# A change to a kernel

A Trainium2 kernel in raw Bass. Each change is traced through the code before it is run; then its result is given, and at the end why.

## The inputs

The reference program's inputs, by name, type and shape:

~~~text
x: float32 [32, 512, 512]
ctx_1024: float32 [32, 512, 512]
L0_ffn_w1: float32 [2048, 512]
L0_ffn_b1: float32 [2048]
L0_ffn_w2: float32 [512, 2048]
L0_ffn_b2: float32 [512]
~~~

## The kernel

This version passes the check below. Parts that the changes do not touch are left out, as marked.

~~~python
from contextlib import ExitStack
import concourse.bass as bass
from concourse import mybir
ALU = mybir.AluOpType
ACT = mybir.ActivationFunctionType
AX = mybir.AxisListType
F32 = mybir.dt.float32
BF16 = mybir.dt.bfloat16
P = 128
BANK = 512
DECAY = 0.9
LN_EPS = 1e-5
Q_EPS = 1e-8
ROUND_POS = 2.0 ** 23
# ... lines 15 to 22 stand in the diff
    eng.wait_ge(sem, count)
def build(nc, x, ctx_in, w1, b1, w2, b2, out):
    NB, S, D = x.shape
    F = w1.shape[0]
    NI = S // P
    KD = D // P
# ... lines 29 to 34 stand in the diff
    out_rows = out.rearrange("b (i p) d -> b p i d", p=P)
    w1_rows = w1.rearrange("(c p) d -> p c d", p=P)
# ... lines 37 to 42 stand in the diff
            return es.enter_context(nc.sbuf_tensor(name, shape, dt))
        def sem(name):
            return es.enter_context(nc.semaphore(name))
        xq = sb("xq", [P, NB * KD * S], BF16)
        arena = xq[:, :].bitcast(F32)
        o = NF * D + NF * D // 2
        rs = [arena[:, o + n * ROW:o + (n + 1) * ROW].rearrange("p (i d) -> p i d", i=NI) for n in range(2)]
        o += 2 * ROW
        ct = [arena[:, o + n * ROW:o + (n + 1) * ROW].rearrange("p (i d) -> p i d", i=NI) for n in range(XS)]
        o += XS * ROW
        xt = [arena[:, o + n * ROW:o + (n + 1) * ROW].rearrange("p (i d) -> p i d", i=NI) for n in range(XS)]
        assert o + XS * ROW == NB * KD * S // 2
        w1T = sb("w1T", [P, KD, F], BF16)
        w2T = sb("w2T", [P, NF, D], BF16)
        ident = sb("ident", [P, P])
        ident_b = sb("ident_b", [P, P], BF16)
        ones = sb("ones", [P, P])
        diag = sb("diag", [P, P])
# ... lines 61 to 71 stand in the diff
        rstd2 = sb("rstd2", [P, NU])
        zrow = sb("zrow", [P, NU])
        qa = zrow
        qb = sb("qb", [P, NU])
        round_any = sb("round_any", [P, 1])
        wmax = [sb("wmax1", [P, NF]), sb("wmax2", [P, KD])]
        sw = [sb("sw1", [P, NF]), sb("sw2", [P, KD])]
        isw = [sb("isw1", [P, NF]), sb("isw2", [P, KD])]
        brow = sb("brow", [NF, P])
# ... lines 81 to 87 stand in the diff
        is2 = sb("is2", [P, 1])
        cmax = sb("cmax", [P, 6])
        cs1 = sb("cs1", [P, NF])
        bq1 = sb("bq1", [P, NF])
        hm = sb("hm", [P, 3, NF])
        hs = sb("hs", [P, NF])
        hb = sb("hb", [P, NF])
        cs2 = sb("cs2", [P, KD])
        bq2 = sb("bq2", [P, KD])
        cs2_bc = sb("cs2_bc", [P, D])
        bq2_bc = sb("bq2_bc", [P, D])
# ... lines 99 to 109 stand in the diff
        decays, impulse = xt[XS - 1][:, 0, :], xt[XS - 1][:, 1, :]
        ps = es.enter_context(nc.psum_tensor("ps", [P, 8, BANK], F32))
        consts_ready = sem("consts_ready")
        gp_step = sem("gp_step")
        ln1_step = sem("ln1_step")
        ln2_step = sem("ln2_step")
        dve_step = sem("dve_step")
        x_loaded = [sem(f"x_loaded{n}") for n in range(XS)]
        ctx_loaded = [sem(f"ctx_loaded{n}") for n in range(XS)]
        ctx_squared = sem("ctx_squared")
        scan_ready = sem("scan_ready")
        scan_scaled = sem("scan_scaled")
        stats1_in = sem("stats1_in")
        stats1_ready = sem("stats1_ready")
        prod_done = sem("prod_done")
        x2_done = sem("x2_done")
        stats2_in = sem("stats2_in")
        stats2_ready = sem("stats2_ready")
        x2_stored = [sem(f"x2_stored{n}") for n in range(XS)]
# ... lines 129 to 135 stand in the diff
        b_turned = sem("b_turned")
        b_kept = sem("b_kept")
        diag_ready = sem("diag_ready")
        spread_ready = sem("spread_ready")
        q_scales = sem("q_scales")
        x2_loaded = [sem(f"x2_loaded{n}") for n in range(2)]
        x_scaled = sem("x_scaled")
        x_int = sem("x_int")
        x_turned = sem("x_turned")
        xq_kept = sem("xq_kept")
        hid_ready = sem("hid_ready")
        hid_maxed = sem("hid_maxed")
        h_scales = sem("h_scales")
        h_ready = sem("h_ready")
        h_scaled = sem("h_scaled")
        h_int = sem("h_int")
        acc_ready = sem("acc_ready")
# ... lines 153 to 168 stand in the diff
            for b in range(2):
                step(b, b, 0)
            with eng.Fori(1, NB // 2) as g:
                for n in range(2):
                    step(g * 2 + n, n, g)
        def singles(eng, step, straight=1):
            for b in range(straight):
                step(b)
            with eng.Fori(straight, NB) as b:
# ... lines 178 to 183 stand in the diff
        def _(sp):
            def store_x2(j, n):
                sp.wait_ge(x2_done, (j + 1) * NI)
                sp.dma_start(x2_dram[bass.ds(j, 1)].rearrange("b p m -> (b p) m"),
                             xt[n].rearrange("p i d -> p (i d)")).then_inc(x2_stored[n], 16)
            def phase_a(j, n, g):
                if isinstance(j, int) and j == XS - 1:
                    sp.wait_ge(dve_step, 1)
                if not is_first(j, XS):
                    sp.wait_ge(x2_stored[n], g * 16)
# ... lines 194 to 204 stand in the diff
            batches(sp, phase_a)
            store_x2(NB - 2, XS - 2)
# ... lines 207 to 235 stand in the diff
            gp.memset(half[:, :], 0.5)
            gp.memset(per_row[:, :], 1.0 / D)
            gp.memset(eps[:, :], LN_EPS)
            gp.memset(ones[:, :], 1.0)
            gp.memset(decays, DECAY)
            gp.memset(neg_half[:, :], -0.5)
            gp.memset(impulse, 0.0)
            gp.memset(ident[:, :], 0.0)
            gp.memset(ident_b[:, :], 0.0).then_inc(gp_step, 1)
            gp.wait_ge(gp_step, 1)
            for m, w in ((impulse, S), (ident[:, :], P), (ident_b[:, :], P)):
# ... lines 247 to 308 stand in the diff
                act.wait_ge(stats1_ready, j + 1)
                for i in range(NI):
# ... lines 311 to 342 stand in the diff
                    act.wait_ge(q_scales, 1)
                for i in range(NI):
# ... lines 345 to 362 stand in the diff
            chained = [0]
            def link(ins):
                chained[0] += 1
                ins.then_inc(dve_step, 1)
                dve.wait_ge(dve_step, chained[0])
            dve.wait_ge(consts_ready, 1)
            link(dve.tensor_tensor_scan(decay_mat, decays, impulse, 0.0, ALU.mult, ALU.add))
            def weights(w):
                rows = (NF, KD)[w]
                dve.wait_ge(w_loaded[w], 16)
                link(dve.tensor_reduce(wmax[w][:, :], w_stage[w].rearrange("p (c d) -> p c d", c=rows), AX.X, ALU.max,
# ... lines 374 to 380 stand in the diff
                    dve.scalar_tensor_tensor(rs[n % 2][:, i, :], xt[n][:, i, :], mean1[:, n, i:i + 1], rs[n % 2][:, i, :],
                                             ALU.subtract, ALU.mult).then_inc(prod_done, 1)
                def stats(i):
                    dve.wait_ge(x2_done, j * NI + i + 1)
                    return dve.bn_stats(st2[:, n, i, :], xt[n][:, i, :])
                def add(i):
# ... lines 387 to 392 stand in the diff
                add(0)
                dve.wait_ge(prod_done, j * NI + 2)
                product(3)
                add(1)
                dve.wait_ge(prod_done, j * NI + 3)
                stats(0)
                add(2)
                dve.wait_ge(prod_done, j * NI + 4)
                stats(1)
                add(3)
                stats(2)
                stats(3).then_inc(stats2_in, 1)
            def phase_a(j, n, g):
                dve.wait_ge(x_loaded[n], (g + 1) * 16)
# ... lines 407 to 418 stand in the diff
                link(dve.tensor_reduce(cmax[:, 1:2], ps[:, 4, 0:P], AX.X, ALU.max))
            def round_bias(b, cs, bq):
                w = b.shape[1]
                t = [rb[:, k, 0:w] for k in range(10)]
                link(dve.reciprocal(t[0], cs))
                link(dve.tensor_tensor(t[1], b, t[0], ALU.mult))
                link(dve.tensor_scalar(t[2], t[1], -ROUND_POS, ROUND_POS, ALU.max, ALU.min))
                link(dve.tensor_scalar(t[3], t[2], 0.0, ROUND_POS, ALU.max, ALU.add))
                link(dve.tensor_scalar(t[4], t[3], ROUND_POS, None, ALU.subtract))
                link(dve.tensor_scalar(t[5], t[2], 0.0, ROUND_POS, ALU.min, ALU.subtract))
                link(dve.tensor_scalar(t[6], t[5], ROUND_POS, None, ALU.add))
                link(dve.tensor_tensor(t[7], t[1], t[2], ALU.subtract))
# ... lines 431 to 437 stand in the diff
            link(dve.tensor_scalar(s1[:, :], cmax[:, 1:2], Q_EPS, 1.0 / 255.0, ALU.max, ALU.mult))
            link(dve.reciprocal(is1[:, :], s1[:, :]))
            link(dve.tensor_scalar(qa[:, :], rstd2[:, :], is1[:, 0:1], None, ALU.mult))
            dve.scalar_tensor_tensor(qb[:, :], mean2[:, :], -1.0, qa[:, :], ALU.mult, ALU.mult).then_inc(q_scales, 1)
            link(dve.tensor_scalar(cs1[:, :], sw[0][:, :], s1[:, 0:1], None, ALU.mult))
# ... lines 443 to 452 stand in the diff
                dve.tensor_scalar(qi[n], x2t[n], ROUND_POS, ROUND_POS, ALU.add, ALU.subtract).then_inc(x_int, 1)
                if not is_first(b):
# ... lines 455 to 461 stand in the diff
            link(dve.tensor_reduce(cmax[:, 2:3], hm[:, 2, :], AX.X, ALU.max))
            link(dve.tensor_scalar(cmax[:, 3:4], cmax[:, 2:3], 0.0, None, ALU.max))
            over_partitions(cmax[:, 3:4], 2)
            link(dve.tensor_scalar(s2[:, :], cmax[:, 1:2], Q_EPS, 1.0 / 255.0, ALU.max, ALU.mult))
            link(dve.reciprocal(is2[:, :], s2[:, :]))
            dve.tensor_scalar(hs[:, :], cs1[:, :], is2[:, 0:1], None, ALU.mult)
            dve.tensor_scalar(hb[:, :], bq1[:, :], is2[:, 0:1], None, ALU.mult).then_inc(h_scales, 1)
            link(dve.tensor_scalar(cs2[:, :], sw[1][:, :], s2[:, 0:1], None, ALU.mult))
            round_bias(b2c[:, :], cs2[:, :], bq2[:, :])
            for k in range(KD):
                dve.tensor_scalar(diag_cs[:, k * P:(k + 1) * P], ident[:, :], cs2[:, k:k + 1], None, ALU.mult)
                last = dve.tensor_scalar(diag_bq[:, k * P:(k + 1) * P], ident[:, :], bq2[:, k:k + 1], None, ALU.mult)
            last.then_inc(diag_ready, 1)
            dve.wait_ge(spread_ready, 3)
# ... lines 476 to 517 stand in the diff
                pe.wait_ge(ctx_squared, j + 1)
                if is_first(j):
                    pe.wait_ge(dve_step, 1)
                for i in range(NI):
                    wait_count(pe, scan_scaled, (j - 1) * NI + i + 1)
                    for k in range(i + 1):
# ... lines 524 to 531 stand in the diff
                pe.matmul(ps[:, 4, 0:P], ones[:, :], diag[:, :], start=True, stop=True).then_inc(spread_ready, 1)
            spread(1)
            def first_product(bank, b, f):
                for k in range(KD):
# ... lines 536 to 547 stand in the diff
                for k in range(KD):
                    for i in range(NI):
                        last = pe.transpose(tp_banks(n)[:, k * S + i * P:k * S + (i + 1) * P], qi[n][:, i, k * P:(k + 1) * P], ident_b[:, :])
# ... lines 551 to 599 stand in the diff
    import concourse.bacc as _bacc
    from concourse import mybir as _mybir
    from concourse.bass_utils import run_bass_kernel_spmd as _run
    nc = _bacc.Bacc("TRN2", target_bir_lowering=False, num_devices=1)
    arrays, args = {}, []
    for name in _INS:
        a = _np.ascontiguousarray(inputs[name])
        arrays[f"in_{name}_dram"] = a
        args.append(nc.dram_tensor(f"in_{name}_dram", a.shape, _mybir.dt.from_np(a.dtype), kind="ExternalInput").ap())
    shape = arrays["in_x_dram"].shape
    args.append(nc.dram_tensor("out_0_dram", shape, _mybir.dt.float32, kind="ExternalOutput").ap())
# ... lines 611 to 613 left out
~~~

## The check

Each version is built for the chip and then run in the instruction-level simulator with its race detector on. The run must end, and the outputs must be finite and agree with the reference within bounds. A version can fail by a data race, a semaphore race, a deadlock, NaN or inf, wrong values, a read of memory that it has not written, or a refusal by the build. The simulator fills memory that was never written with NaN and refuses most reads of bytes that still belong to an earlier tile.

## Change 1, to the kernel above

~~~diff
--- before.py
+++ after.py
@@ -15,8 +15,10 @@
 ROUND_ANY = 1.5 * 2.0 ** 23
 XS = 4
 HQ = 8
-OT = 2
-HV = 4
+HV = 2
+HB = 4
+KEPT = 4
+AHEAD = 2
 def wait_count(eng, sem, count):
     if isinstance(count, int) and count <= 0:
         return
@@ -29,6 +31,15 @@
     NF = F // P
     NU = NB * NI
     ROW = NI * D
+    NP2 = NF // 2
+    NC = NF - 2 * KEPT
+    def spread_over(n, k):
+        return [(q + 1) * k // n > q * k // n for q in range(n)]
+    kept_b = spread_over(NP2, KEPT)
+    order_b = [(NC // 2 + sum(kept_b[:q])) if kept_b[q] else q - sum(kept_b[:q]) for q in range(NP2)]
+    kept_c = spread_over(NF, 2 * KEPT)
+    order_c = [(NC + sum(kept_c[:q])) if kept_c[q] else q - sum(kept_c[:q]) for q in range(NF)]
+    place_c = {f: q for q, f in enumerate(order_c)}
     assert D == BANK and S == BANK and NI == KD == 4 and NF % HQ == 0 and NB % XS == 0
     x_rows = x.rearrange("b (i p) d -> b p i d", p=P)
     ctx_rows = ctx_in.rearrange("b (i p) d -> b p i d", p=P)
@@ -37,6 +48,7 @@
     w2_rows = w2.rearrange("(k p) f -> p k f", p=P)
     b1_rows = b1.rearrange("(c p) -> c p", p=P)
     b2_rows = b2.rearrange("(k p) -> k p", p=P)
+    h_dram = nc.dram_tensor("hidden_scratch", [NB, KEPT, P, 2 * S], F32, kind="Internal").ap()
     x2_dram = nc.dram_tensor("x2_scratch", [NB, P, ROW], F32, kind="Internal").ap()
     with ExitStack() as es:
         def sb(name, shape, dt=F32):
@@ -61,11 +73,12 @@
         st1 = sb("st1", [P, XS, NI, 6])
         st2 = sb("st2", [P, XS, NI, 6])
         rowmax = sb("rowmax", [P, XS, NI])
-        pw = sb("pw", [P, 2, 10, NI])
-        half = sb("half", [P, NI])
-        neg_half = sb("neg_half", [P, NI])
-        per_row = sb("per_row", [P, NI])
-        eps = sb("eps", [P, NI])
+        pw1 = sb("pw1", [P, 8, NI])
+        pw2 = sb("pw2", [P, 10, XS * NI])
+        half = sb("half", [P, XS * NI])
+        neg_half = sb("neg_half", [P, XS * NI])
+        per_row = sb("per_row", [P, XS * NI])
+        eps = sb("eps", [P, XS * NI])
         mean1 = sb("mean1", [P, XS, NI])
         rstd1 = sb("rstd1", [P, XS, NI])
         mean2 = sb("mean2", [P, NU])
@@ -81,7 +94,7 @@
         brow2 = sb("brow2", [KD, P])
         b1c = sb("b1c", [P, NF])
         b2c = sb("b2c", [P, KD])
-        rb = sb("rb", [P, 10, NF])
+        rb = pw2
         s1 = sb("s1", [P, 1])
         is1 = sb("is1", [P, 1])
         s2 = sb("s2", [P, 1])
@@ -99,11 +112,14 @@
         work = sb("work", [P, 4 * ROW + 2 * D])
         x2t = [work[:, n * ROW:(n + 1) * ROW].rearrange("p (i d) -> p i d", i=NI) for n in range(2)]
         qi = [work[:, (4 + n) * ROW // 2:(5 + n) * ROW // 2].bitcast(BF16).rearrange("p (i d) -> p i d", i=NI) for n in range(2)]
-        hv = work[:, 2 * ROW:2 * ROW + HV * S].rearrange("p (n t) -> p n t", n=HV)
+        hkeep = [work[:, 3 * ROW + n * 2 * S:3 * ROW + (n + 1) * 2 * S].rearrange("p (n t) -> p n t", n=2) for n in range(2)]
+        hmax = work[:, 4 * ROW:4 * ROW + NB * NF]
+        x2c = work[:, 0:ROW].rearrange("p (i d) -> p i d", i=NI)
+        hload = [work[:, ROW + n * 2 * S:ROW + (n + 1) * 2 * S].rearrange("p (n t) -> p n t", n=2) for n in range(2)]
+        ot = work[:, 2 * ROW:3 * ROW].rearrange("p (i d) -> p i d", i=NI)
         hq = work[:, 3 * ROW:3 * ROW + HQ * S // 2].bitcast(BF16).rearrange("p (n t) -> p n t", n=HQ)
-        ot = work[:, 4 * ROW:4 * ROW + OT * D].rearrange("p (i d) -> p i d", i=OT)
+        hv = work[:, 4 * ROW:4 * ROW + HV * S].rearrange("p (n t) -> p n t", n=HV)
         decay_mat = work[:, 4 * ROW:4 * ROW + S]
-        hmax = work[:, 4 * ROW + S:4 * ROW + S + NB * NF]
         diag_cs, diag_bq = ot[:, 0, :], ot[:, 1, :]
         w_stage = [arena[:, 0:NF * D], work[:, 0:4 * ROW]]
         w_int_rows = arena[:, NF * D:NF * D + NF * D // 2].bitcast(BF16)
@@ -129,7 +145,6 @@
         w_loaded = [sem(f"w_loaded{n}") for n in range(2)]
         b_loaded = sem("b_loaded")
         w_scale = sem("w_scale")
-        w_shifted = sem("w_shifted")
         w_int = sem("w_int")
         w_turned = sem("w_turned")
         w_kept = sem("w_kept")
@@ -153,16 +168,20 @@
         acc_read = sem("acc_read")
         out_scales = sem("out_scales")
         hq_used = sem("hq_used")
-        x2c_loaded = [sem(f"x2c_loaded{n}") for n in range(2)]
+        h_copied = sem("h_copied")
+        h_stored = [sem(f"h_stored{n}") for n in range(2)]
+        h_loaded = [sem(f"h_loaded{n}") for n in range(2)]
+        x2c_loaded = sem("x2c_loaded")
         bias_added = sem("bias_added")
         out_ready = sem("out_ready")
-        out_stored = [sem(f"out_stored{n}") for n in range(2)]
+        out_stored = sem("out_stored")
         NG = NB // XS
+        STRAIGHT = AHEAD * XS
         block = es.enter_context(nc.Block())
         def batches(eng, step):
-            for j in range(XS):
-                step(j, j, 0)
-            with eng.Fori(1, NG) as g:
+            for j in range(STRAIGHT):
+                step(j, j % XS, j // XS)
+            with eng.Fori(AHEAD, NG) as g:
                 for n in range(XS):
                     step(g * XS + n, n, g)
         def pairs(eng, step):
@@ -178,6 +197,9 @@
                 step(b)
         def is_first(j, n=1):
             return isinstance(j, int) and j < n
+        def weight_pieces(j):
+            at = {2: (0, 0), 3: (0, 2), 5: (1, 0), 6: (1, 2)}.get(j) if isinstance(j, int) else None
+            return [(at[0], at[1]), (at[0], at[1] + 1)] if at else []
         def tp_banks(n):
             return ps[:, 4 + 2 * n:6 + 2 * n, :].rearrange("p n e -> p (n e)").bitcast(BF16)
         @block.sync
@@ -194,11 +216,12 @@
                 sp.dma_start(xt[n], x_rows[bass.ds(j, 1)].rearrange("b p i d -> (b p) i d")).then_inc(x_loaded[n], 16)
                 wait_count(sp, scan_ready, (j - XS + 1) * NI)
                 sp.dma_start(ct[n], ctx_rows[bass.ds(j, 1)].rearrange("b p i d -> (b p) i d")).then_inc(ctx_loaded[n], 16)
-                if is_first(j) :
+                if isinstance(j, int) and j == 1:
+                    sp.dma_start(w_stage[0].rearrange("p (c d) -> p c d", c=NF), w1_rows).then_inc(w_loaded[0], 16)
+                if isinstance(j, int) and j == 2:
                     sp.dma_start(brow[:, :], b1_rows).then_inc(b_loaded, 16)
                     sp.dma_start(brow2[:, :], b2_rows).then_inc(b_loaded, 16)
-                    sp.dma_start(w_stage[0].rearrange("p (c d) -> p c d", c=NF), w1_rows).then_inc(w_loaded[0], 16)
-                if isinstance(j, int) and j == 1:
+                if isinstance(j, int) and j == 4:
                     sp.dma_start(w_stage[1].rearrange("p (k f) -> p k f", k=KD), w2_rows).then_inc(w_loaded[1], 16)
                 if not is_first(j, 2):
                     store_x2(j - 2, (n - 2) % XS)
@@ -207,29 +230,53 @@
             store_x2(NB - 1, XS - 1)
             for n in range(XS):
                 sp.wait_ge(x2_stored[n], 16 * NG)
-            def load_x2(b, n, loaded):
-                sp.dma_start(x2t[n].rearrange("p i d -> p (i d)"),
-                             x2_dram[bass.ds(b, 1)].rearrange("b p m -> (b p) m")).then_inc(loaded[n], 16)
+            def store_kept(b, k):
+                sp.wait_ge(h_copied, b * KEPT + k + 1)
+                sp.dma_start(h_dram[bass.ds(b, 1), k].rearrange("b p m -> (b p) m"),
+                             hkeep[k % 2].rearrange("p n t -> p (n t)")).then_inc(h_stored[k % 2], 16)
             def phase_b(b, n, g):
                 if is_first(b):
                     sp.wait_ge(w_turned, 16)
+                if not is_first(b, 2):
+                    for k in range(KEPT // 2):
+                        store_kept(b - 2, k)
                 wait_count(sp, x_int, b - 1)
-                load_x2(b, n, x2_loaded)
+                sp.dma_start(x2t[n].rearrange("p i d -> p (i d)"),
+                             x2_dram[bass.ds(b, 1)].rearrange("b p m -> (b p) m")).then_inc(x2_loaded[n], 16)
+                if not is_first(b, 2):
+                    for k in range(KEPT // 2, KEPT):
+                        store_kept(b - 2, k)
             pairs(sp, phase_b)
-            sp.wait_ge(x_int, NB)
-            def store_out(b, n):
+            for b in (NB - 2, NB - 1):
+                for k in range(KEPT):
+                    store_kept(b, k)
+            for n in range(2):
+                sp.wait_ge(h_stored[n], 16 * NB * KEPT // 2)
+            def load_kept(b, k):
+                if k >= 2:
+                    sp.wait_ge(h_scaled, b * NF + place_c[NC + 2 * (k - 2) + 1] + 1)
+                else:
+                    wait_count(sp, h_scaled, (b - 1) * NF + place_c[NC + 2 * (k - 2 + KEPT) + 1] + 1)
+                sp.dma_start(hload[k % 2].rearrange("p n t -> p (n t)"),
+                             h_dram[bass.ds(b, 1), k].rearrange("b p m -> (b p) m")).then_inc(h_loaded[k % 2], 16)
+            def store_out(b):
                 sp.wait_ge(out_ready, (b + 1) * NI)
-                sp.dma_start(out_rows[bass.ds(b, 1)].rearrange("b p i d -> (b p) i d"), x2t[n]).then_inc(out_stored[n], 16)
-            def phase_c(b, n, g):
-                if not is_first(b, 2):
-                    sp.wait_ge(out_stored[n], g * 16)
-                load_x2(b, n, x2c_loaded)
+                sp.dma_start(out_rows[bass.ds(b, 1)].rearrange("b p i d -> (b p) i d"), x2c).then_inc(out_stored, 16)
+            def phase_c(b):
+                load_kept(b, 0)
+                load_kept(b, 1)
                 if not is_first(b):
-                    store_out(b - 1, 1 - n)
-            pairs(sp, phase_c)
-            store_out(NB - 1, 1)
-            for n in range(2):
-                sp.wait_ge(out_stored[n], 16 * (NB // 2))
+                    store_out(b - 1)
+                for k in range(2, KEPT - 1):
+                    load_kept(b, k)
+                wait_count(sp, out_stored, b * 16)
+                sp.dma_start(x2c.rearrange("p i d -> p (i d)"),
+                             x2_dram[bass.ds(b, 1)].rearrange("b p m -> (b p) m")).then_inc(x2c_loaded, 16)
+                for k in range(max(2, KEPT - 1), KEPT):
+                    load_kept(b, k)
+            singles(sp, phase_c)
+            store_out(NB - 1)
+            sp.wait_ge(out_stored, 16 * NB)
         @block.gpsimd
         def _(gp):
             gp.memset(round_any[:, :], ROUND_ANY)
@@ -247,62 +294,59 @@
                 last = gp.affine_select(out=m, in_=m, compare_op=ALU.not_equal, fill=1.0, base=0,
                                         pattern=[[-1, w]], channel_multiplier=1)
             last.then_inc(consts_ready, 1)
-            def row_stats(w, st, mean, done, base):
+            def row_stats(pw, st, mean, done, base):
+                n = st.shape[1]
                 me, mo, ve, vo = (st[:, :, k] for k in (1, 4, 2, 5))
-                t = [pw[:, w, k, :] for k in range(8)]
+                t = [pw[:, k, :] for k in range(8)]
                 gp.tensor_tensor(t[0], me, mo, ALU.add)
                 gp.tensor_tensor(t[1], ve, vo, ALU.add)
                 gp.tensor_tensor(t[2], me, mo, ALU.subtract).then_inc(done, 1)
                 gp.wait_ge(done, base + 1)
-                gp.tensor_tensor(mean, t[0], half[:, :], ALU.mult)
-                gp.tensor_tensor(t[3], t[1], per_row[:, :], ALU.mult)
-                gp.tensor_tensor(t[4], t[2], half[:, :], ALU.mult).then_inc(done, 1)
+                gp.tensor_tensor(mean, t[0], half[:, 0:n], ALU.mult)
+                gp.tensor_tensor(t[3], t[1], per_row[:, 0:n], ALU.mult)
+                gp.tensor_tensor(t[4], t[2], half[:, 0:n], ALU.mult).then_inc(done, 1)
                 gp.wait_ge(done, base + 2)
-                gp.tensor_tensor(t[5], t[3], eps[:, :], ALU.add)
+                gp.tensor_tensor(t[5], t[3], eps[:, 0:n], ALU.add)
                 gp.tensor_tensor(t[6], t[4], t[4], ALU.mult).then_inc(done, 1)
                 gp.wait_ge(done, base + 3)
                 gp.tensor_tensor(t[7], t[5], t[6], ALU.add).then_inc(done, 1)
                 return t[7]
-            def second_stats(j, n):
-                cols = bass.ds(j * NI, NI)
-                wait_count(gp, stats2_ready, j)
-                gp.wait_ge(stats2_in, j + 1)
-                var = row_stats(1, st2[:, n], pw[:, 1, 8, :], ln2_step, j * 4)
-                gp.wait_ge(ln2_step, j * 4 + 4)
-                gp.tensor_tensor(pw[:, 1, 9, :], var, var, ALU.add)
+            def second_stats(g):
+                cols = bass.ds(g * (XS * NI), XS * NI)
+                wait_count(gp, stats2_ready, g)
+                gp.wait_ge(stats2_in, (g + 1) * XS)
+                mean = pw2[:, 8, :]
+                var = row_stats(pw2, st2[:, :, :, :].rearrange("p n i k -> p (n i) k"), mean, ln2_step, g * 4)
+                gp.wait_ge(ln2_step, g * 4 + 4)
+                gp.tensor_tensor(pw2[:, 9, :], var, var, ALU.add)
                 gp.tensor_tensor(rstd2[:, cols], var, neg_half[:, :], ALU.pow)
-                gp.tensor_tensor(mean2[:, cols], pw[:, 1, 0, :], half[:, :], ALU.mult)
-                gp.tensor_tensor(zrow[:, cols], rowmax[:, n, :], pw[:, 1, 8, :], ALU.subtract).then_inc(stats2_ready, 1)
+                gp.tensor_tensor(mean2[:, cols], pw2[:, 0, :], half[:, :], ALU.mult)
+                gp.tensor_tensor(zrow[:, cols], rowmax[:, :, :].rearrange("p n i -> p (n i)"), mean, ALU.subtract).then_inc(stats2_ready, 1)
+            def int_weights(w, k):
+                if k == 0:
+                    gp.wait_ge(w_scale, w + 1)
+                rows = (NF, KD)[w] // 4
+                quarter = w_stage[w][:, k * 4 * D:(k + 1) * 4 * D]
+                for c in range(rows):
+                    row = quarter.rearrange("p (c d) -> p c d", c=rows)[:, c, :]
+                    last = gp.tensor_scalar(row, row, isw[w][:, k * rows + c:k * rows + c + 1], ROUND_ANY, ALU.mult, ALU.add)
+                last.then_inc(gp_step, 1)
+                gp.wait_ge(gp_step, 2 + 4 * w + k)
+                if w == 1:
+                    gp.wait_ge(w_turned, 2 * k + 2)
+                gp.tensor_scalar(w_int_rows[:, k * 4 * D:(k + 1) * 4 * D], quarter, 1.0, -ROUND_ANY, ALU.mult, ALU.add).then_inc(w_int, 1)
             def phase_a(j, n, g):
+                wait_count(gp, stats1_ready, j)
                 gp.wait_ge(stats1_in, j + 1)
-                var = row_stats(0, st1[:, n], mean1[:, n, :], ln1_step, j * 4)
+                var = row_stats(pw1, st1[:, n], mean1[:, n, :], ln1_step, j * 4)
                 gp.wait_ge(ln1_step, j * 4 + 4)
-                gp.tensor_tensor(rstd1[:, n, :], var, neg_half[:, :], ALU.pow).then_inc(stats1_ready, 1)
-                if not is_first(j):
-                    second_stats(j - 1, (n - 1) % XS)
-                if isinstance(j, int) and j in (1, 2):
-                    gp.wait_ge(w_shifted, j)
-                    if j == 2:
-                        gp.wait_ge(w_turned, 8)
-                    gp.tensor_scalar(w_int_rows, w_stage[j - 1], 1.0, -ROUND_ANY, ALU.mult, ALU.add).then_inc(w_int, 1)
+                gp.tensor_tensor(rstd1[:, n, :], var, neg_half[:, 0:NI], ALU.pow).then_inc(stats1_ready, 1)
+                if n == 1 and not is_first(j, XS):
+                    second_stats(g - 1)
+                for w, k in weight_pieces(j):
+                    int_weights(w, k)
             batches(gp, phase_a)
-            second_stats(NB - 1, XS - 1)
-            def outputs(b, n):
-                gp.wait_ge(bias_added, b + 1)
-                for i in range(NI):
-                    gp.wait_ge(acc_read, b * NI + i + 1)
-                    gp.tensor_tensor(x2t[n][:, i, :], x2t[n][:, i, :], ot[:, i % OT, :], ALU.add).then_inc(out_ready, 1)
-            def phase_c(b, n, g):
-                gp.wait_ge(x2c_loaded[n], (g + 1) * 16)
-                if is_first(b):
-                    gp.wait_ge(out_scales, 1)
-                for i in range(NI):
-                    last = gp.tensor_tensor(x2t[n][:, i, :], x2t[n][:, i, :], bq2_bc[:, :], ALU.add)
-                last.then_inc(bias_added, 1)
-                if not is_first(b):
-                    outputs(b - 1, 1 - n)
-            pairs(gp, phase_c)
-            outputs(NB - 1, 1)
+            second_stats(NG - 1)
         @block.scalar
         def _(act):
             def scale_scan(j, n):
@@ -311,32 +355,44 @@
                     act.wait_ge(scan_ready, j * NI + i + 1)
                     wait_count(act, x2_done, (j - 2) * NI + i + 1)
                     act.activation(rs[n % 2][:, i, :], ps[:, i, :], ACT.Copy, scale=rstd1[:, n, i:i + 1]).then_inc(scan_scaled, 1)
-            def weights(w):
-                act.wait_ge(w_scale, w + 1)
-                if w == 0:
-                    act.wait_ge(consts_ready, 1)
-                rows = (NF, KD)[w]
-                stage = w_stage[w].rearrange("p (c d) -> p c d", c=rows)
-                for c in range(rows):
-                    last = act.activation(stage[:, c, :], stage[:, c, :], ACT.Identity, bias=round_any[:, :], scale=isw[w][:, c:c + 1])
-                last.then_inc(w_shifted, 1)
-                if w == 0:
+            def keep_weights(w, k):
+                if (w, k) == (0, 0):
                     act.wait_ge(b_turned, 1)
                     act.activation(b1c[:, :], ps[:, 7, 0:NF], ACT.Copy)
                     act.activation(b2c[:, :], ps[:, 7, NF:NF + KD], ACT.Copy).then_inc(b_kept, 1)
-                whole = (w1T, w2T)[w][:, :, :].rearrange("p a b -> p (a b)")
-                for h in range(8):
-                    act.wait_ge(w_turned, 8 * w + h + 1)
-                    act.activation(whole[:, h * 1024:(h + 1) * 1024], ps[:, 4 + h % 4, :].bitcast(BF16), ACT.Copy).then_inc(w_kept, 1)
+                for h in range(2):
+                    act.wait_ge(w_turned, 8 * w + 2 * k + h + 1)
+                    bank = ps[:, 4 + (2 * k + h) % 4, :].bitcast(BF16)
+                    if w == 0:
+                        act.activation(w1T[:, 2 * h:2 * h + 2, k * 4 * P:(k + 1) * 4 * P], bank.rearrange("p (a f) -> p a f", a=2),
+                                       ACT.Copy).then_inc(w_kept, 1)
+                    else:
+                        act.activation(w2T[:, 8 * h:8 * h + 8, k * P:(k + 1) * P], bank.rearrange("p (a f) -> p a f", a=8),
+                                       ACT.Copy).then_inc(w_kept, 1)
             def phase_a(j, n, g):
                 act.wait_ge(ctx_loaded[n], (g + 1) * 16)
                 act.activation(ct[n], ct[n], ACT.Square).then_inc(ctx_squared, 1)
                 if not is_first(j):
                     scale_scan(j - 1, (n - 1) % XS)
-                if isinstance(j, int) and j in (1, 2):
-                    weights(j - 1)
+                if isinstance(j, int):
+                    for w, k in weight_pieces(j - 1):
+                        keep_weights(w, k)
             batches(act, phase_a)
             scale_scan(NB - 1, XS - 1)
+            def keep_sums(b, places):
+                for q in places:
+                    if kept_b[q]:
+                        k = order_b[q] - NC // 2
+                        act.wait_ge(hid_ready, b * NP2 + q + 1)
+                        if k >= 2:
+                            qf = order_b.index(NC // 2 + k - 2)
+                            act.wait_ge(hid_maxed, b * NP2 + qf + 1)
+                            act.wait_ge(h_stored[k % 2], b * (8 * KEPT) + 16 * (k // 2))
+                        elif not is_first(b):
+                            qf = order_b.index(NC // 2 + k - 2 + KEPT)
+                            act.wait_ge(hid_maxed, (b - 1) * NP2 + qf + 1)
+                            act.wait_ge(h_stored[k % 2], b * (8 * KEPT))
+                        act.activation(hkeep[k % 2], ps[:, 2 * (q % 2):2 * (q % 2) + 2, :], ACT.Copy).then_inc(h_copied, 1)
             def phase_b(b, n, g):
                 act.wait_ge(x2_loaded[n], (g + 1) * 16)
                 if is_first(b):
@@ -345,18 +401,29 @@
                     u = b * NI + i
                     last = act.activation(x2t[n][:, i, :], x2t[n][:, i, :], ACT.Relu, bias=qb[:, bass.ds(u, 1)], scale=qa[:, bass.ds(u, 1)])
                 last.then_inc(x_scaled, 1)
+                if not is_first(b):
+                    keep_sums(b - 1, range(NP2 // 2))
                 if is_first(b):
                     for m in range(XS):
                         act.wait_ge(x2_stored[m], 16 * NG)
                 act.wait_ge(x_turned, b + 1)
                 act.activation(xq[:, bass.ds(b * (KD * S), KD * S)], tp_banks(n), ACT.Copy).then_inc(xq_kept, 1)
+                if not is_first(b):
+                    keep_sums(b - 1, range(NP2 // 2, NP2))
             pairs(act, phase_b)
+            keep_sums(NB - 1, range(NP2))
             act.wait_ge(h_scales, 1)
             def phase_c(b):
-                for f in range(NF):
-                    act.wait_ge(h_ready, b * NF + f + 1)
-                    wait_count(act, h_int, b * NF + f - HV + 1)
-                    act.activation(hv[:, f % HV, :], ps[:, f % HV, :], ACT.Relu, bias=hb[:, f:f + 1], scale=hs[:, f:f + 1]).then_inc(h_scaled, 1)
+                for q, f in enumerate(order_c):
+                    wait_count(act, h_int, b * NF + q - HV + 1)
+                    if kept_c[q]:
+                        k, half_of = divmod(f - NC, 2)
+                        act.wait_ge(h_loaded[k % 2], b * (8 * KEPT) + 16 * (k // 2 + 1))
+                        src = hload[k % 2][:, half_of, :]
+                    else:
+                        act.wait_ge(h_ready, b * NC + f + 1)
+                        src = ps[:, f % HB, :]
+                    act.activation(hv[:, q % HV, :], src, ACT.Relu, bias=hb[:, f:f + 1], scale=hs[:, f:f + 1]).then_inc(h_scaled, 1)
             singles(act, phase_c)
         @block.vector
         def _(dve):
@@ -374,7 +441,7 @@
                                        apply_absolute_value=True))
                 link(dve.tensor_scalar(sw[w][:, :], wmax[w][:, :], Q_EPS, 1.0 / 127.0, ALU.max, ALU.mult))
                 dve.reciprocal(isw[w][:, :], sw[w][:, :]).then_inc(w_scale, 1)
-            def make_x2(j, n):
+            def make_x2(j, n, g):
                 dve.wait_ge(stats1_ready, j + 1)
                 def product(i):
                     dve.wait_ge(scan_scaled, j * NI + i + 1)
@@ -387,6 +454,8 @@
                     dve.tensor_tensor_reduce(xt[n][:, i, :], rs[n % 2][:, i, :], xt[n][:, i, :], 1.0, -3.0e38, ALU.add, ALU.max,
                                              rowmax[:, n, i:i + 1]).then_inc(x2_done, 1)
                 product(0)
+                if n == 0:
+                    wait_count(dve, stats2_ready, g)
                 product(1)
                 dve.wait_ge(prod_done, j * NI + 1)
                 product(2)
@@ -407,12 +476,12 @@
                 for i in range(NI):
                     last = dve.bn_stats(st1[:, n, i, :], xt[n][:, i, :])
                 last.then_inc(stats1_in, 1)
-                if isinstance(j, int) and j in (1, 2):
-                    weights(j - 1)
                 if not is_first(j):
-                    make_x2(j - 1, (n - 1) % XS)
+                    make_x2(j - 1, (n - 1) % XS, g - 1 if n == 0 else g)
+                if isinstance(j, int) and j in (1, 4):
+                    weights(j // 4)
             batches(dve, phase_a)
-            make_x2(NB - 1, XS - 1)
+            make_x2(NB - 1, XS - 1, NG - 1)
             def over_partitions(col, spread):
                 dve.tensor_scalar(diag[:, :], ident[:, :], col, None, ALU.mult).then_inc(diag_ready, 1)
                 dve.wait_ge(spread_ready, spread)
@@ -431,7 +500,7 @@
                 link(dve.tensor_tensor(t[8], t[4], t[6], ALU.add))
                 link(dve.tensor_tensor(t[9], t[8], t[7], ALU.add))
                 link(dve.tensor_tensor(bq, t[9], cs, ALU.mult))
-            dve.wait_ge(stats2_ready, NB)
+            dve.wait_ge(stats2_ready, NG)
             link(dve.tensor_tensor(zrow[:, :], zrow[:, :], rstd2[:, :], ALU.mult))
             link(dve.tensor_reduce(cmax[:, 0:1], zrow[:, :], AX.X, ALU.max))
             over_partitions(cmax[:, 0:1], 1)
@@ -443,10 +512,15 @@
             dve.wait_ge(b_kept, 1)
             round_bias(b1c[:, :], cs1[:, :], bq1[:, :])
             def hidden_max(b):
-                for m in range(NF // 2):
-                    dve.wait_ge(hid_ready, b * (NF // 2) + m + 1)
-                    dve.tensor_reduce(hmax[:, bass.ds(b * NF + 2 * m, 2)], ps[:, 2 * (m % 2):2 * (m % 2) + 2, :],
-                                      AX.X, ALU.max).then_inc(hid_maxed, 1)
+                for q in range(NP2):
+                    if kept_b[q]:
+                        k = order_b[q] - NC // 2
+                        dve.wait_ge(h_copied, b * KEPT + k + 1)
+                        sums = hkeep[k % 2]
+                    else:
+                        dve.wait_ge(hid_ready, b * NP2 + q + 1)
+                        sums = ps[:, 2 * (q % 2):2 * (q % 2) + 2, :]
+                    dve.tensor_reduce(hmax[:, bass.ds(b * NF + 2 * order_b[q], 2)], sums, AX.X, ALU.max).then_inc(hid_maxed, 1)
             def phase_b(b, n, g):
                 dve.wait_ge(x_scaled, b + 1)
                 wait_count(dve, x_turned, b - 1)
@@ -455,7 +529,7 @@
                     hidden_max(b - 1)
             pairs(dve, phase_b)
             hidden_max(NB - 1)
-            dve.wait_ge(hid_maxed, NB * NF // 2)
+            dve.wait_ge(hid_maxed, NB * NP2)
             link(dve.tensor_reduce(hm[:, 0, :], hmax.rearrange("p (b f) -> p f b", f=NF), AX.X, ALU.max))
             link(dve.tensor_tensor(hm[:, 1, :], hm[:, 0, :], cs1[:, :], ALU.mult))
             link(dve.tensor_tensor(hm[:, 2, :], hm[:, 1, :], bq1[:, :], ALU.add))
@@ -476,42 +550,57 @@
             dve.tensor_copy(cs2_bc[:, :], ps[:, 5, :])
             dve.tensor_copy(bq2_bc[:, :], ps[:, 6, :]).then_inc(out_scales, 1)
             dve.wait_ge(out_scales, 1)
+            for n in range(2):
+                dve.wait_ge(h_stored[n], 16 * NB * KEPT // 2)
             def scale_out(b):
                 for i in range(NI):
                     dve.wait_ge(acc_ready, b * NI + i + 1)
-                    wait_count(dve, out_ready, b * NI + i - OT + 1)
-                    dve.tensor_tensor(ot[:, i % OT, :], ps[:, 4 + i, :], cs2_bc[:, :], ALU.mult).then_inc(acc_read, 1)
+                    wait_count(dve, out_ready, (b - 1) * NI + i + 1)
+                    dve.tensor_tensor(ot[:, i, :], ps[:, 4 + i, :], cs2_bc[:, :], ALU.mult).then_inc(acc_read, 1)
+            def add_bias(b, i):
+                dve.wait_ge(x2c_loaded, (b + 1) * 16)
+                dve.tensor_tensor(x2c[:, i, :], x2c[:, i, :], bq2_bc[:, :], ALU.add).then_inc(bias_added, 1)
+            def add_out(b, i):
+                dve.wait_ge(bias_added, b * NI + i + 1)
+                dve.wait_ge(acc_read, b * NI + i + 1)
+                dve.tensor_tensor(x2c[:, i, :], x2c[:, i, :], ot[:, i, :], ALU.add).then_inc(out_ready, 1)
             def phase_c(b):
-                for f in range(NF):
-                    if f == 3 and not is_first(b):
+                for q in range(NF):
+                    if q == NI and not is_first(b):
                         scale_out(b - 1)
-                    dve.wait_ge(h_scaled, b * NF + f + 1)
-                    if f < HQ - 1:
-                        wait_count(dve, hq_used, (b - 1) * (NF - 1) + f + HQ + 1)
-                    elif f == HQ - 1:
+                    if NI < q <= 2 * NI and not is_first(b):
+                        add_out(b - 1, q - NI - 1)
+                    if q >= NF - NI:
+                        add_bias(b, q - NF + NI)
+                    dve.wait_ge(h_scaled, b * NF + q + 1)
+                    if q < HQ - 1:
+                        wait_count(dve, hq_used, (b - 1) * (NF - 1) + q + HQ + 1)
+                    elif q == HQ - 1:
                         wait_count(dve, acc_ready, b * NI)
                     else:
-                        dve.wait_ge(hq_used, b * (NF - 1) + f - HQ + 1)
-                    dve.tensor_scalar(hq[:, f % HQ, :], hv[:, f % HV, :], ROUND_POS, ROUND_POS, ALU.add, ALU.subtract).then_inc(h_int, 1)
+                        dve.wait_ge(hq_used, b * (NF - 1) + q - HQ + 1)
+                    dve.tensor_scalar(hq[:, q % HQ, :], hv[:, q % HV, :], ROUND_POS, ROUND_POS, ALU.add, ALU.subtract).then_inc(h_int, 1)
             singles(dve, phase_c, straight=2)
             scale_out(NB - 1)
+            for i in range(NI):
+                add_out(NB - 1, i)
         @block.tensor
         def _(pe):
-            def weights(w):
-                pe.wait_ge(w_int, w + 1)
-                if w == 0:
+            def turn_weights(w, k):
+                pe.wait_ge(w_int, 4 * w + k + 1)
+                if (w, k) == (0, 0):
                     pe.wait_ge(b_loaded, 32)
                     pe.transpose(ps[:, 7, 0:NF], brow[:, :], ident[0:NF, 0:NF])
                     pe.transpose(ps[:, 7, NF:NF + KD], brow2[:, :], ident[0:KD, 0:KD]).then_inc(b_turned, 1)
                     pe.wait_ge(b_kept, 1)
-                for h in range(8):
-                    wait_count(pe, w_kept, 8 * w + h - 3)
-                    bank = ps[:, 4 + h % 4, :].bitcast(BF16)
+                for h in range(2):
+                    wait_count(pe, w_kept, 8 * w + 2 * k + h - 3)
+                    bank = ps[:, 4 + (2 * k + h) % 4, :].bitcast(BF16)
                     for n in range(8):
                         if w == 0:
-                            at = (8 * (h % 2) + n) * D + (h // 2) * P
+                            at = k * 4 * D + (n % 4) * D + (2 * h + n // 4) * P
                         else:
-                            at = (n % KD) * F + (2 * h + n // KD) * P
+                            at = k * F + (8 * h + n) * P
                         last = pe.transpose(bank[:, n * P:(n + 1) * P], w_int_rows[:, at:at + P], ident_b[:, :])
                     last.then_inc(w_turned, 1)
             def phase_a(j, n, g):
@@ -524,8 +613,8 @@
                         last = pe.matmul(ps[:, i, :], decay_mat[:, (i - k) * P:(i - k + 1) * P], ct[n][:, k, :],
                                          start=(k == 0), stop=(k == i))
                     last.then_inc(scan_ready, 1)
-                if isinstance(j, int) and j in (1, 2):
-                    weights(j - 1)
+                for w, k in weight_pieces(j - 1 if isinstance(j, int) else None):
+                    turn_weights(w, k)
             batches(pe, phase_a)
             def spread(turn):
                 pe.wait_ge(diag_ready, turn)
@@ -536,12 +625,20 @@
                     last = pe.matmul(ps[:, bank, :], w1T[:, k, f * P:(f + 1) * P], xq[:, bass.ds(b * (KD * S) + k * S, S)],
                                      start=(k == 0), stop=(k == KD - 1))
                 return last
-            def hidden(b, m):
-                if m == 0:
+            def hidden(b, q):
+                if q == 0:
                     pe.wait_ge(xq_kept, b + 1)
-                wait_count(pe, hid_maxed, b * (NF // 2) + m - 1)
-                first_product(2 * (m % 2), b, 2 * m)
-                first_product(2 * (m % 2) + 1, b, 2 * m + 1).then_inc(hid_ready, 1)
+                if q >= 2:
+                    before, bb = q - 2, b
+                else:
+                    before, bb = q - 2 + NP2, b - 1
+                if not is_first(bb, 0):
+                    if kept_b[before]:
+                        pe.wait_ge(h_copied, bb * KEPT + order_b[before] - NC // 2 + 1)
+                    else:
+                        pe.wait_ge(hid_maxed, bb * NP2 + before + 1)
+                first_product(2 * (q % 2), b, 2 * order_b[q])
+                first_product(2 * (q % 2) + 1, b, 2 * order_b[q] + 1).then_inc(hid_ready, 1)
             def turn_x(b, n):
                 pe.wait_ge(x_int, b + 1)
                 wait_count(pe, xq_kept, b - 1)
@@ -551,49 +648,64 @@
                 last.then_inc(x_turned, 1)
             def phase_b(b, n, g):
                 if not is_first(b):
-                    for m in range(NF // 4):
-                        hidden(b - 1, m)
+                    for q in range(NP2 // 2):
+                        hidden(b - 1, q)
                 turn_x(b, n)
                 if not is_first(b):
-                    for m in range(NF // 4, NF // 2):
-                        hidden(b - 1, m)
+                    for q in range(NP2 // 2, NP2):
+                        hidden(b - 1, q)
             pairs(pe, phase_b)
-            for m in range(NF // 2):
-                hidden(NB - 1, m)
+            for q in range(NP2):
+                hidden(NB - 1, q)
             spread(2)
             def hidden_chunk(b, f):
-                wait_count(pe, h_scaled, b * NF + f - HV + 1)
-                first_product(f % HV, b, f).then_inc(h_ready, 1)
-            def second_product(b, f):
-                pe.wait_ge(h_int, b * NF + f + 1)
+                if f >= HB:
+                    pe.wait_ge(h_scaled, b * NF + place_c[f - HB] + 1)
+                else:
+                    wait_count(pe, h_scaled, (b - 1) * NF + place_c[f - HB + NC] + 1)
+                first_product(f % HB, b, f).then_inc(h_ready, 1)
+            def second_product(b, q):
+                pe.wait_ge(h_int, b * NF + q + 1)
                 for i in range(NI):
-                    if f == 0:
+                    if q == 0:
                         wait_count(pe, acc_read, (b - 1) * NI + i + 1)
-                    last = pe.matmul(ps[:, 4 + i, :], hq[:, f % HQ, i * P:(i + 1) * P], w2T[:, f, :],
-                                     start=(f == 0), stop=(f == NF - 1))
-                    if f == NF - 1:
+                    last = pe.matmul(ps[:, 4 + i, :], hq[:, q % HQ, i * P:(i + 1) * P], w2T[:, order_c[q], :],
+                                     start=(q == 0), stop=(q == NF - 1))
+                    if q == NF - 1:
                         last.then_inc(acc_ready, 1)
-                if f < NF - 1:
+                if q < NF - 1:
                     last.then_inc(hq_used, 1)
             LAG = 4
+            GAP = 2
             def phase_c(b):
-                for f in range(NF):
+                per = -(-NF // NC)
+                late = [(-1, q) for q in range(NF - LAG, NF)]
+                own = [(0, q) for q in range(NF - LAG)]
+                for f in range(NC):
                     hidden_chunk(b, f)
-                    if f < LAG - 1:
-                        if not is_first(b):
-                            second_product(b - 1, NF - LAG + 1 + f)
-                    elif f >= LAG:
-                        second_product(b, f - LAG)
-                    if is_first(b) and f == LAG - 1:
+                    if is_first(b) and f == HB - 1:
                         pe.wait_ge(diag_ready, 3)
                         pe.matmul(ps[:, 5, :], ones[:, :], diag_cs, start=True, stop=True)
                         pe.matmul(ps[:, 6, :], ones[:, :], diag_bq, start=True, stop=True).then_inc(spread_ready, 1)
                         pe.wait_ge(out_scales, 1)
-                second_product(b, NF - LAG)
-            pe.wait_ge(hid_maxed, NB * NF // 2)
+                    if late:
+                        for _, q in late[:per]:
+                            if not is_first(b):
+                                second_product(b - 1, q)
+                        late = late[per:]
+                        left = GAP
+                    elif left > 1:
+                        left -= 1
+                    else:
+                        for _, q in own[:per]:
+                            second_product(b, q)
+                        own = own[per:]
+                for _, q in own:
+                    second_product(b, q)
+            pe.wait_ge(hid_maxed, NB * NP2)
             singles(pe, phase_c)
-            for f in range(NF - LAG + 1, NF):
-                second_product(NB - 1, f)
+            for q in range(NF - LAG, NF):
+                second_product(NB - 1, q)
 _INS = ["x", "ctx_1024", "L0_ffn_w1", "L0_ffn_b1", "L0_ffn_w2", "L0_ffn_b2"]
 def kernel(**inputs):
     import numpy as _np
~~~

### Trace

1. Hunks, in diff order.
 - Constants: HV=2, HB=4, KEPT=4, AHEAD=2; OT is removed.
 - New orders `kept_b`, `order_b`, `kept_c`, `order_c`, `place_c`; new DRAM `h_dram`.
 - `pw` splits into `pw1` and `pw2`; constants widen to 16 columns; `rb = pw2`.
 - `work` is re-cut into hkeep, hmax, x2c, hload, ot, hq and hv.
 - Semaphores: h_copied, h_stored, h_loaded added; x2c_loaded and out_stored become single; w_shifted goes.
 - Eight straight phase-A trips; weights handled in quarters on gp, PE and ACT.
 - gp second stats per group of four; gp leaves phase C, and DVE takes the bias and output adds.
 - Phase B: ACT copies half of the hidden sums and SP stores them. Phase C: SP reloads them; PE has a new schedule.

2. Sizes. `w_stage[1]` is 4*ROW = 8192 = KD*F, so F=2048 and NF=16. The arena assert gives 12288 + 10*2048 = NB*1024, so NB=32, NG=8, NC=8, NP2=8. kept_b is odd q and order_b = 0,4,1,5,2,6,3,7. order_c = 0,8,1,9,...,7,15, so place_c[f]=2f for f<8 and place_c[8+m]=2m+1. Small buffers: before 80+16+160 = 256 floats, after 32+160+64 = 256. No growth.

3. `work` in floats, 9216 in all. Phase B: x2t 0-4096, qi 4096-6144, hkeep 6144-8192, hmax 8192-8704 (over decay_mat). Phase C: x2c 0-2048, hload 2048-4096, ot 4096-6144, hq 6144-8192, hv 8192-9216. Live pairs within a phase are disjoint. decay_mat is last read by PE scans; hmax's first write follows `hid_ready`, later on PE, whose matmuls complete in program order per the Trainium skill's TensorE page.

4. Is `sp.wait_ge(x_int, NB)` missed before hload overwrites x2t[1]? SP first waits `h_stored[n]` for 16*32*4//2 = 1024. The last store follows h_copied of batch 31, which follows hid_ready of batch 31, which follows turn_x(31) with `pe.wait_ge(x_int, b + 1)` = 32. Covered. hq over hkeep: DVE waits both h_stored totals after out_scales. hv over hmax: ACT waits h_scales, after the linked reduce.

5. Weights. gp at j=2,3 handles w=0 quarters; PE and ACT follow at j=3,4. DVE `weights(0)` at j=1 raises w_scale to 1. gp_step starts at 1, and `2 + 4 * w + k` runs 2..9, one increment each. For w=1, w_int_rows quarter k is rewritten after w_turned >= 2k+2, and piece (0,k) gives exactly those two turns from quarter k. The pointer scalar and immediate of the new gp `tensor_scalar` are SBUF fp32, with no PSUM operand.

6. Transpose layout. w=0: n reads file row 4k+n%4, column chunk 2h+n//4; the bank viewed as a=2 lands in `w1T[:, 2h:2h+2, k*4P:...]`. It agrees. w=1: chunk 8h+n of row block k lands in `w2T[:, 8h+n, kP:]`. It agrees. Bank reuse with m=2k+h waits w_kept m-3, so m-4 is out; bank 7 is reused after b_kept.

7. Can phase A lock? ACT(3) does scale_scan(2) before keep_weights, and PE(3) needs that and w_int from gp(2). gp(2) posts stats1_ready before waiting on w_scale from DVE(1). At j=5, gp posts stats1_ready 6, then second_stats(0) needs stats2_in 4 from DVE(4), then w_scale 2, also from DVE(4). SP loads w2 at j=4 after x2_stored[0] >= 16, and that store was issued at j=2. No cycle.

8. Grouped stats. Slot 0 of st2 and rowmax is rewritten by make_x2(4g). Its `wait_count(dve, stats2_ready, g)` precedes any `add` or `stats`. gp runs second_stats(g-1) at trip 4g+1, which needs stats1_in 4g+2, posted by DVE before that make_x2. It needs stats2_in 4g, from the previous DVE trip. Closed, and group 7 is handled after the loop. The reuse of pw2 as rb follows `dve.wait_ge(stats2_ready, NG)`.

9. Phase B banks. Odd q always uses banks 2,3 and is read by ACT alone; even q uses 0,1, read by DVE alone. hidden(b,3) waits h_copied of q=1; hidden(b,2) waits hid_maxed b*8+1; hidden(b,0) waits (b-1)*8+7; hidden(b,1) waits h_copied (b-1)*4+4. No bank is shared live. All hid_maxed = 256 before phase C includes DVE's reads of the copies, hence ACT's PSUM reads.

10. hkeep reuse. k=2 waits hid_maxed of q=1 and h_stored[0] >= 32b+16. k=0 of the next batch waits 32b and hid_maxed of q=5. Each matches two stores per slot per batch. Does SP's order lock? ACT(b) copying k=2 of batch b-1 needs SP(b+1)'s first stores. SP(b) ends with stores of (b-2,2..3), copied in ACT(b-1). SP(b+1) stores k=0,1 before its x_int wait. Batches 30 and 31 are stored after the loop. Closes.

11. Phase C on PE. per=2: f=0,1 run old q 12..15, f=2 idles, f=3..7 run own q 0..9, and the tail runs 10,11. All sixteen occur, 12..15 after the loop for batch 31. hidden_chunk(b,0) waits (b-1)*16+9, the scaling of f=4 in bank 0; f=3 waits +15, f=7 in bank 3. At b=0, f=3 performs the spread before second_product(0,0), so banks 5,6 are read by DVE under out_scales first. w2T uses `order_c[q]`, so products match.

12. hq slots. q=0 waits hq_used 15(b-1)+9, product 8 of the old batch; q=6 waits +15; q=7 waits acc_ready 4b; q=8 waits 15b+1. These match. hv: ACT at q waits h_int q-1, so q-2 is consumed.

13. hload. load(b,2) waits place_c[9]+1=4, both halves of k=0. load(b,0) waits (b-1)*16+12, f=13 scaled. load(b,1) waits 16b. ACT waits 32b+16 or +32. Consistent, and never two DMAs in flight on one h_loaded semaphore.

14. Does store_out before load k=2 lock phase C? store_out(b-1) needs add_out at DVE q=5..8, each issued before that trip's h_scaled wait, so at most q=7 is needed: k=0,1, already loaded. scale_out(b-1) at q=4 needs acc_ready from PE f=1, which depends only on batch b-1. PE f=3 needs acc_read, given at DVE q=4. Then x2c loads after out_stored 16b and add_bias at q=12 waits for it. Load k=3 needs h_scaled 8. The chain advances.

15. x2c values: add_bias, then add_out waits bias_added and acc_read, then out_ready, then the store. ot[i] is rewritten after `out_ready` of the batch before. The final drain runs scale_out(31), add_out, and SP waits out_stored 512.

16. Numeric change: gp may round the product before adding ROUND_ANY, where the Trainium skill gives ScalarE's affine a single rounding. Only near-ties can move, by one weight step.

17. No fault was found. The riskiest access is ACT refilling hkeep while DVE and SP read it; `act.wait_ge(hid_maxed, ...)` and `act.wait_ge(h_stored[k % 2], ...)` close it. The forecast is a pass, with residual doubt over the unprinted lines.

Verdict before the run: it passes the check (chance of passing: 88 in 100).

### Result

The version passed the check.

## Why change 1 passed

A near version failed with a data race:

~~~text
RaceCondition: Single-core race (core 0)
WRITE(work) without proper synchronization with prior op READ(work) that updates h_stored0 to 1024, but this WRITE only waited on h_stored0 >= 1008. The prior op is SDMA packets on HWDGE queue of SP (qSPDynamicHW) engines 0,1,2,3,4,5,6,7,8,9,10,11,12,13,14,15 (#258 on engine 0).
Prior Instruction I-295 :  SP DMACopy wait:S[h_copied]>=127 out=[dt.float32@hidden_scratch_set+16515072:[[1024, 128], [1, 1024]]] in=[dt.float32@work_set+6144:[[9216, 128], [1, 1024]]] queue=qSPDynamicHW mode=Copy oob_is_err=True cce_op=AluOpType.bypass single_packet=False ant_dge_precooked=True  update:S[h_stored0]+=16
[cut]
~~~

From that version to this one:

~~~diff
--- before.py
+++ after.py
@@ -551,4 +551,6 @@
             dve.tensor_copy(bq2_bc[:, :], ps[:, 6, :]).then_inc(out_scales, 1)
             dve.wait_ge(out_scales, 1)
+            for n in range(2):
+                dve.wait_ge(h_stored[n], 16 * NB * KEPT // 2)
             def scale_out(b):
                 for i in range(NI):
~~~

The easiest place to break is the reuse of `work` from float 6144: `hkeep` and phase C's `hq` start there, and SP may still be reading `hkeep` for its last stores when DVE first writes `hq`. DVE's loop over `h_stored[n]`, up to 1024 each, placed after `out_scales`, keeps it right.

The near version differs only by lacking that loop. Its message names the DMA: the wait on `h_copied` of 127 is 31*4+2+1, batch 31, k=2, reading `work` from 6144 into slot offset 126*131072 = 16515072, and raising `h_stored0` to 1024. The write had only 1008 = 31*32+16, ACT's `h_stored` wait before that copy.

The message, as cut here, leaves the writer unnamed; it is likely DVE's `hq` at q=0. There `order_c[0]` is 0, an unkept chunk that ACT reads from PSUM, so no `h_loaded` stands behind it. From q=1 a kept chunk carries SP's own wait for 1024 through `h_loaded` and `h_scaled`.

The rule comes from the message, and the Trainium skill agrees on DMA: only the full completion count shows that a transfer has finished.

On a chip. No chip run of this version is shown, and a pass in the simulator leaves that open.

The trace in hindsight. The forecast was right. Step 4 decided it: "DVE waits both h_stored totals after out_scales" is the very wait the near version lacks, and its 1024 matches the message. Step 17 picked ACT's refill of `hkeep` as the riskiest access; that is closed as quoted, but the near run broke on the later reuse, which step 4 had already closed. Step 16 rests on a guess about how GpSimd rounds; the pass shows only that the values stayed within the check's bounds. The pass also settles, in the simulator, the deadlock questions of steps 7, 10 and 14.

To carry over. When one phase's buffer is laid over another that a DMA still reads, check that the engine writing first waits for the DMA's final total, itself or through a chain, and test the first trip separately, since later trips may inherit the wait through loads that the first does not use.
